# A change to a kernel

A Trainium2 kernel in raw Bass. Each change is traced through the code before it is run; then its result is given, and at the end why.

## The inputs

From the reference program:

~~~python
kernel_name = 'mk_prb_d2_jaxref_r8_4517a7'
~~~

The reference program's inputs, by name, type and shape:

~~~text
L0_attn_h: float32 [16, 256, 128]
L0_attn_Wqvk: float32 [128, 384]
L0_attn_Wo: float32 [128, 128]
L0_ffn_router_w: float32 [8, 128]
L0_ffn_router_b: float32 [8]
L0_ffn_W: float32 [8, 128, 256]
L0_ffn_V: float32 [8, 128, 256]
L0_ffn_W_out: float32 [8, 256, 128]
L1_attn_Wq: float32 [8, 16, 16]
L1_attn_Wk: float32 [8, 16, 16]
L1_attn_Wv: float32 [8, 16, 16]
L1_attn_W1: float32 [128, 128]
L1_attn_W2: float32 [128, 128]
L1_attn_gn_w: float32 [128]
L1_attn_gn_b: float32 [128]
L1_ffn_Wr: float32 [128, 8]
L1_ffn_br: float32 [8]
L1_ffn_W1: float32 [8, 128, 512]
L1_ffn_b1: float32 [8, 512]
L1_ffn_W2: float32 [8, 512, 128]
L1_ffn_b2: float32 [8, 128]
~~~

## The kernel

This version passes the check below. Parts that the changes do not touch are left out, as marked.

~~~python
from contextlib import ExitStack
import concourse.bass as bass
from concourse import mybir
F32 = mybir.dt.float32
F32R = mybir.dt.float32r
BF16 = mybir.dt.bfloat16
U32 = mybir.dt.uint32
ALU = mybir.AluOpType
ACT = mybir.ActivationFunctionType
AX = mybir.AxisListType
ds = bass.ds
P = 128
B, S, D = 16, 256, 128
N = B * S
NT = N // P
TB = S // P
EPS = 1e-5
H0, HD0 = 16, 8
H1, HD1 = 8, 16
E = 8
# ... lines 21 to 26 left out
CLEARS = 8
# ... lines 28 to 44 left out
PROJ1 = 2 * P + E
UNITS = E * FC
AHEAD = 3
def build(nc, a, out):
    ctx = ExitStack()
    with ctx:
        def sb(name, shape, dt=F32, where=ctx):
            return where.enter_context(nc.sbuf_tensor(name, shape, dt))
        def sem(name):
            return ctx.enter_context(nc.semaphore(name))
# ... lines 55 to 66 left out
        before = sb("before", [P, P], BF16)
        ones_h = sb("ones_h", [P, P], BF16)
        moments = sb("moments", [P, NT, 2])
        var = sb("var", [P, NT])
        std = sb("std", [P, NT])
        rstd = sb("rstd", [P, NT])
        shift = sb("shift", [P, NT])
        w1_raw = sb("w1_raw", [P, 2 * P + PROJ1])
        w1_qk = [sb(f"w1_qk_{i}", [P, 2 * P]) for i in ("hi", "lo")]
# ... lines 76 to 82 stand in the diff
        eps = sb("eps", [P, 1])
        warm = sb("warm", [P, 1])
        rb1_s = sb("rb1_s", [P, H1])
        gates = sb("gates", [P, NT, E])
        pick_p = sb("pick_p", [P, 2, NT])
        era = ExitStack()
        y_top = sb("y_top", [P, NT, D], where=era)
        v_all = sb("v_all", [P, NT, H0 + 1, HD0], where=era)
        logits0 = sb("logits0", [P, NT, E], where=era)
        w_q = sb("w_q", [P, P], where=era)
        w_k = sb("w_k", [P, P], where=era)
        w_vr = sb("w_vr", [P, D + E], where=era)
        rb0 = sb("rb0", [P, E], where=era)
        w_o = sb("w_o", [P, D], where=era)
# ... lines 97 to 141 left out
        era = ExitStack()
        x_hl = sb("x_hl", [P, 2, N], where=era)
        gT = sb("gT", [P, 2 * P], where=era)
        w1_h = sb("w1_h", [P, E, FH1], where=era)
        w1_l = sb("w1_l", [P, E, FH1], where=era)
        w_raw = sb("w_raw", [P, 2, FH1], where=era)
        w1_first = sb("w1_first", [P, FH1], where=era)
# ... lines 149 to 155 stand in the diff
            p1 = sb("p1", [P, NT, E], where=part)
            p1_s = sb("p1_s", [P, 3, NT], where=part)
            p1_x = sb("p1_x", [P, 2, NT, E], where=part)
# ... lines 159 to 165 stand in the diff
            with ExitStack() as sub:
                sc = sb("sc", [P, 2, 3, 512], where=sub)
                v1_ring = sb("v1_ring", [P, 2, TB, H1, HD1], where=sub)
                o1_ring = sb("o1_ring", [P, 2, S], where=sub)
                ret = sb("ret", [P, 4, TB, D], where=sub)
                sq = sb("sq", [P, 2, TB, D], where=sub)
                ss1, sd1, rs1 = (sb(n, [P, 2, TB, H1], where=sub) for n in ("ss1", "sd1", "rs1"))
                z = sb("z", [P, 2, TB, D], where=sub)
                zT = sb("zT", [P, 2, S], where=sub)
                at1_ring = sb("at1_ring", [P, 2, TB, D], where=sub)
        with ExitStack() as part:
            acc = sb("acc", [P, BLK], where=part)
# ... lines 178 to 184 left out
        ps = ctx.enter_context(nc.psum_tensor("ps", [P, 8, 512], F32))
        x_in = [sem(f"x_in{c}") for c in range(len(ARRIVE) - 1)]
        w_in, late_in, experts_in = sem("w_in"), sem("late_in"), sem("experts_in")
# ... lines 188 to 194 left out
        xn_ready = sem("xn_ready")
        xn_second = sem("xn_second")
        kept = [sem(f"kept{v}") for v in range(4)]
        tr_done = sem("tr_done")
# ... lines 199 to 220 left out
        x1_half = sem("x1_half")
        xh_put, xl_put = sem("xh_put"), sem("xl_put")
        p1_mm = sem("p1_mm")
# ... lines 224 to 230 stand in the diff
        ss_done, sd_done, z_a, z_b, z_done, zt_mm, zt_put = (
            sem(n) for n in ("ss_done", "sd_done", "z_a", "z_b", "z_done", "zt_mm", "zt_put"))
        gates_done, gt_mm, gt_put, gates_out = (
# ... lines 234 to 240 left out
        CREDIT = 2
        credits = [qk_res, qk_lo, v_mm, v_put, xl_put, qk1_scaled, qk1_res, qk1_lo, p1_mm, lg1_put]
        block = ctx.enter_context(nc.Block())
        def num(g): return g[0] * RING + g[1]
# ... lines 245 to 247 left out
        def known(g): return isinstance(g[0], int)
# ... lines 249 to 261 left out
        def half_ring(g, after):
            return (g[1] - after) // 2 % 2
# ... lines 264 to 271 left out
        def wait_kept(eng, times):
            for v in range(4):
                eng.wait_ge(kept[v], times * 16 * B // 4)
# ... lines 275 to 280 left out
        def r32(ap):
            return ap.bitcast(F32R)
        def run_sequences(eng, step, peel=0):
            for b in range(peel):
                step(b, b % 4)
            with eng.Fori(peel // 4, B // 4 - 1) as ii:
                for v in range(4):
                    step(ii * 4 + v, v)
            for b in range(B - 4, B):
                step(b, b % 4)
        def filled(b, v, each):
            return b // 4 * each if isinstance(b, int) else (b - v) * (each // 4)
        def more(b, k):
            return not isinstance(b, int) or b + k < B
        def ps_t1(u): return ps[:, u, 0:S]
        def ps_qk1(u): return ps[:, 2 + u, :]
        def ps_p1(u, t): return ps[:, 4 + 2 * u + t, 0:PROJ1]
        def p1_both(u): return ps[:, 4 + 2 * u:6 + 2 * u, 0:PROJ1]
# ... lines 299 to 302 left out
        ps_zt = ps[:, 7, S:2 * S]
# ... lines 304 to 323 left out
        def _(sp):
# ... lines 325 to 327 left out
            for dst, name in ((tables[:, :, :], "tables"), (rank_e[:, :, :], "rank_e"), (places[:, :], "places"), (w_o[:, :], "w_o"),
                              (w1_raw[:, :], "w1_raw"), (upto[:, :], "upto"), (w2_a[:, :], "w2_a"), (gn_w[:, :], "gn_w"),
                              (gn_b[:, :], "gn_b"), (rb1[:, :], "rb1"), (b2[:, :], "b2")):
                sp.dma_start(dst, a[name]).then_inc(late_in, 16)
            def keep_parts(b, v):
                sp.wait_ge(qk_lo, b + 1 + CREDIT)
                sp.dma_start(qk_parts[ds(b, 1)].rearrange("o c i p t -> p (o c i) t"), qk_p[:, v, :, :, :].rearrange("p c i t -> p (c i) t"))\
                  .then_inc(qk_stored[v], 16)
            def load_pair(b, half, r):
                rows = 3 * HD0
# ... lines 338 to 341 left out
                for j in range(3):
                    sp.dma_start(q_st[j * rows:(j + 1) * rows, r, :, :].rearrange("p h t -> p (h t)"), src).then_inc(stack_in[r], 16)
            def keep_xn(b, v):
                sp.wait_ge(xn_ready, (b + 1) * TB)
                sp.dma_start(x_rows[ds(b * S, S)].rearrange("(t p) d -> p t d", p=P), xn_ring[:, v, :, :]).then_inc(kept[v], 16)
# ... lines 347 to 380 left out
            def clear(c):
                rows = y_tok.rearrange("(p r) d -> p (r d)", p=P).rearrange("p (c n k) -> p c n k", c=CLEARS, k=512)
                sp.dma_start(rows[:, c], zero[:, :].unsqueeze(1).broadcast_to([P, 2 * N * D // P // CLEARS // 512, 512])).then_inc(cleared, 16)
# ... lines 384 to 408 left out
            sp.dma_start(gam[:, :, :], a["gam"]).then_inc(late_in, 16)
# ... lines 410 to 413 left out
            for u in range(2):
                load_raw("w1_e", u, u)
            def keep_parts1(b, v):
                sp.wait_ge(qk1_lo, b + 1 + CREDIT)
                sp.dma_start(qk_parts[ds(b, 1)].rearrange("o c i p t -> p (o c i) t"), qk1_p[:, v, :, :, :].rearrange("p c i t -> p (c i) t"))\
                  .then_inc(qk1_stored[v], 16)
            def keep_x(b, v):
                sp.wait_ge(xl_put, b + 1 + CREDIT)
                sp.dma_start(x_hl[:, :, ds(b * S, S)], xr[:, v, :, :]).then_inc(kept[v], 16)
            for b in range(2):
                keep_x(b, b)
            qk1_rows = qk_parts.rearrange("b c i (d h) t -> b c (i d) (h t)", d=HD1)
            def load_sequence(b, r, loaded):
                load_queries(b, r, loaded)
                load_keys(b, r, loaded)
            def load_queries(b, r, loaded):
                rows = 3 * HD1
                src = qk1_rows[ds(b, 1), 0].rearrange("o (i d) c -> (o d) i c", d=HD1)
                for j, parts in enumerate((3, 3, 2)):
                    sp.dma_start(q1_st[j * rows:j * rows + parts * HD1, ds(r, 1), :, :].rearrange("p o h t -> p (o h t)"),
                                 src[:, 0:parts, :]).then_inc(loaded, 16)
            def load_keys(b, r, loaded):
                rows = 3 * HD1
                for first, end, parts in ((0, 2, 3), (2, 3, 2)):
                    src = qk1_rows[ds(b, 1), 1, first * HD1:end * HD1].rearrange("o d c -> (o d) c")
                    n = (end - first) * HD1
                    sp.dma_start(k1_st[first * rows:first * rows + n * parts, ds(r, 1), :, :].rearrange("p o h t -> p (o h t)"),
                                 src.unsqueeze(1).broadcast_to([n, parts, H1 * S])).then_inc(loaded, 16)
            def keep1(b, v):
                if more(b, 2):
                    keep_x(b + 2, (v + 2) % 4)
                keep_parts1(b, v)
            for b in range(4):
                if b == 2:
                    for n in range(2):
                        sp.wait_ge(qk1_stored[n], 32)
                        load_sequence(n, n, stack1_in[n])
                keep1(b, b)
            load_first(0)
            with sp.Fori(1, B // 4 - 1) as ii:
                for v in range(4):
                    keep1(ii * 4 + v, v)
            for b in range(B - 4, B):
                keep1(b, b % 4)
                for n, after in ((2, B - 4), (3, B - 1)):
                    if b == after:
                        sp.wait_ge(qk1_stored[n], 32)
                        load_sequence(n, n, stack1_in[n])
            for v in range(4):
                sp.wait_ge(qk1_stored[v], 16 * (B // 4 + 1))
# ... lines 464 to 487 left out
            def load_gate(j, e):
                sp.dma_start(gate_b[:, e, :], gate_rows[e:e + 1, ds(j * BLK, BLK)].broadcast_to([P, BLK])).then_inc(gate_in[e], 16)
# ... lines 490 to 512 left out
        def _(pool):
            for s in credits:
                pool.sem_inc(s, CREDIT)
# ... lines 516 to 524 left out
            def low0(b, v):
                pool.wait_ge(qk_mid, b + 1)
                nc.gpsimd.tensor_tensor(qk_p[:, v, :, 2, :], qk_rest[:, v % 2, :, :], qk_p[:, v, :, 1, :], ALU.subtract).then_inc(qk_lo, 1)
            def middle_parts(b, v):
                pool.wait_ge(qk_res, b + 1 + CREDIT)
# ... lines 530 to 539 left out
            pool.wait_ge(v_put, B + CREDIT)
            for u in range(2):
                put_values(u, u)
            def mark_tiles():
                pool.wait_ge(tiles_marked, 1)
                nc.gpsimd.tensor_tensor(of_tile[:, :, 0, :], in_tile[:, :, :],
                                        places[:, P + 2 * NT:].unsqueeze(2).broadcast_to([P, 2 * NT, ST]), ALU.mult).then_inc(tiles_known, 1)
                nc.gpsimd.tensor_tensor(of_tile[:, :, 1, :], in_tile[:, :, :],
                                        places[:, P:P + 2 * NT].unsqueeze(2).broadcast_to([P, 2 * NT, ST]), ALU.mult).then_inc(tiles_known, 1)
            def collect(first, end):
                for c in range(first, end):
                    pool.indirect_dma_start(out=xg[:, c, :], out_offset=None, in_=x_rows,
                                            in_offset=bass.IndirectOffsetOnAxis(ap=tok_in[:, c:c + 1], axis=0)).then_inc(expert_rows, 16)
# ... lines 553 to 557 left out
            for b in range(B - 2):
# ... lines 559 to 565 left out
                if b in (2, 3):
                    collect((b - 2) * ST // 2, (b - 1) * ST // 2)
                if b == MIDDLE * RING // GPB0 - 1:
# ... lines 569 to 586 stand in the diff
                pool.wait_ge(first_in, e * 16 + 16)
                nc.gpsimd.tensor_tensor(w_raw[:, v, :], w_raw[:, v, :], w1_first[:, :], ALU.subtract).then_inc(centred, 1)
            for b in range(3, 5):
                values(b, b % 2)
            centre(0, 0)
            def step(b, u, e):
                if not isinstance(b, int) or b == 3:
                    pool.wait_ge(pv1_done, b * 2 + 2)
                    values(b + 2, u % 2)
                if more(b, -1) and (not isinstance(b, int) or b >= 1):
                    pool.wait_ge(z_a, b)
                    tiles = z[:, 1 - u % 2, :, :]
                    nc.gpsimd.tensor_tensor(tiles, tiles, gn_w[:, :].unsqueeze(1).broadcast_to([P, TB, D]), ALU.mult).then_inc(z_b, 1)
                    pool.wait_ge(z_b, b)
                    nc.gpsimd.tensor_tensor(tiles, tiles, sg[:, ds((b - 1) * TB, TB), :], ALU.add).then_inc(z_done, 1)
                if u % 2 == 1 and more(b, 1):
                    centre(e + 1, 1 - u // 2)
                if u % 2 == 0 and more(b, 0):
                    pool.wait_ge(w1_hi, e + 1)
                    nc.gpsimd.tensor_tensor(r32(w1_l[:, ds(e, 1), :].rearrange("p o f -> p (o f)")), w_raw[:, u // 2, :],
                                            w1_h[:, ds(e, 1), :].rearrange("p o f -> p (o f)"), ALU.subtract).then_inc(w1_lo, 1)
            def put_ones():
                nc.gpsimd.memset(x_hl[0:1, 0, :], 1.0).then_inc(ones_put, 1)
                nc.gpsimd.memset(x_hl[0:1, 1, :], 0.0).then_inc(ones_put, 1)
            def low_w2(e):
                pool.wait_ge(w2_hi, e + 1)
                nc.gpsimd.tensor_tensor(r32(w2_l[:, e, :]), w_raw[:, e % 2, :], w2_h[:, e, :], ALU.subtract).then_inc(w2_lo, 1)
# ... lines 614 to 617 left out
            with pool.Fori(1, 3) as ii:
                for u in range(4):
                    step(ii * 4 + u, u, ii * 2 + u // 2)
                    tiles = ds((ii * 4 + (u - 4)) * (NT // PARTS), NT // PARTS)
                    nc.gpsimd.tensor_tensor(order[:, tiles, :, :], order[:, tiles, :, :],
                                            p1[:, tiles, :].unsqueeze(2).broadcast_to([P, NT // PARTS, E, E]), ALU.mult).then_inc(gates_done, 1)
# ... lines 624 to 627 left out
            def add_expert(j, e):
                pool.wait_ge(yv, j * E + e + 1)
                if e:
                    if e > 1:
                        pool.wait_ge(summed, j * (E - 1) + e - 1)
                    nc.gpsimd.tensor_tensor(acc[:, :], acc[:, :], yt[:, e % 2, :], ALU.add).then_inc(summed, 1)
# ... lines 634 to 643 left out
        def _(act):
            for dst, name in ((ident[:, :], "ident"), (w_q[:, :], "w_q"), (w_k[:, :], "w_k"), (w_vr[:, :], "w_vr"), (rb0[:, :], "rb0")):
                act.dma_start(dst, a[name]).then_inc(w_in, 16)
            def deviation(b, v):
                act.wait_ge(moments_done, (b + 1) * TB)
                nc.scalar.activation(std[:, v * TB:(v + 1) * TB], mom0[:, v, :, 1], ACT.Sqrt, bias=eps[:, 0:1]).then_inc(std_ready, 1)
            def normalise0(b, v):
                act.wait_ge(rstd_ready, 2 * b + 2)
                for t in range(TB):
                    n = v * TB + t
                    nc.scalar.activation(xn_ring[:, v, t, :], x[:, ds(b * TB + t, 1), :].rearrange("p o c -> p (o c)"), ACT.Identity,
                                         bias=shift[:, n:n + 1], scale=rstd[:, n:n + 1]).then_inc(xn_ready, 1)
            def parts0(b, v):
# ... lines 657 to 660 left out
                act.wait_ge(qk_stored[v], filled(b, v, 16) + 16)
                nc.scalar.activation(qk_p[:, v, :, 0, :], ps_qk(u).rearrange("p (c t) -> p c t", c=2), ACT.Copy).then_inc(qk_hi, 1)
                act.wait_ge(v_mm, b + 1 + CREDIT)
                nc.scalar.activation(v_all[:, ds(b * TB, TB), :, :].rearrange("p t h d -> p t (h d)"),
                                     ps_v(u), ACT.Copy).then_inc(v_put, 1)
                if more(b, 3):
                    if not isinstance(b, int) or b >= 1:
                        act.wait_ge(tr_done, b)
                        act.wait_ge(kept[(v + 3) % 4], filled(b + 3, (v + 3) % 4, 16))
# ... lines 670 to 678 left out
            def negate_max(g):
# ... lines 680 to 682 left out
                nc.scalar.activation(m_neg[:, at(g, 4), :], ps_m, ACT.Copy, scale=-1.0).then_inc(mneg_done, 1)
            def evacuate(g):
# ... lines 685 to 687 left out
                nc.scalar.activation(o_ring[:, at(g, 2), :], ps_o, ACT.Copy).then_inc(o_evac, 1)
            def put_heads0(b, u):
# ... lines 690 to 692 left out
                nc.scalar.activation(wvn[:, u, :], ps_wv, ACT.Copy).then_inc(wvn_done, 1)
            wait_kept(act, 1)
            act.wait_ge(qk_lo, B + CREDIT)
# ... lines 696 to 713 left out
            def middle():
                for c in range(SLOTS // 512):
                    act.wait_ge(xgt_mm, c + 1)
                    nc.scalar.activation(xgT[:, c * 512:(c + 1) * 512], ps[:, c, :], ACT.Copy).then_inc(xgt_put, 1)
# ... lines 718 to 726 left out
            def put_down(e):
                act.wait_ge(down_mm, e + 1)
                nc.scalar.activation(y_sb[:, 2 * e:2 * e + 2, :].rearrange("p c d -> p (c d)"), ps[:, 4 + e % 2, 0:2 * D], ACT.Copy)\
                  .then_inc(y_put, 1)
            run_slots(act, G0, slot, middle, peel=2, tail=TAIL0)
            def deviation1(n, tiles):
# ... lines 733 to 747 stand in the diff
                act.wait_ge(kept[v], filled(b, v, 16) + 16 * B // 4)
                nc.scalar.activation(r32(xr[:, v, 0, :]), ps_t1(v % 2), ACT.Copy).then_inc(xh_put, 1)
# ... lines 750 to 768 stand in the diff
            normalise(1, 1)
            high_x(0, 0)
            normalise(2, 0)
            high_x(1, 1)
            def step1(b, v):
                parts(b, v)
                if isinstance(b, int) and b == 3:
# ... lines 776 to 782 stand in the diff
                if known_block(j) != 0 or m >= 4:
                    act.wait_ge(y_mm, n - 3)
                nc.scalar.activation(r32(f_h[:, m % 4, :]), ps[:, m % 4, :], ACT.Relu).then_inc(f_hi, 1)
            def put_heads(g):
                heads = ps_r1.rearrange("p (t h r) -> p t h r", t=TB, h=GH)[:, :, :, 0:HD1]
# ... lines 788 to 799 left out
                nc.scalar.activation(sq[:, u, :, g[1] % 2 * GH * HD1:(g[1] % 2 + 1) * GH * HD1]
                                     .rearrange("p t (h d) -> p t h d", h=GH), heads, ACT.Square).then_inc(ret_put, 1)
            def evacuate1(g):
                act.wait_ge(pv1_done, num(g) + 1)
                if past(g, 2):
# ... lines 805 to 810 stand in the diff
                    for v in range(3):
                        act.wait_ge(kept[v], 2 * 16 * B // 4)
                    act.wait_ge(qk1_lo, B + CREDIT)
                b = due(g, 5)
                if b is not None:
                    act.wait_ge(ss_done, b + 1)
                    if past(g, 9):
                        act.wait_ge(rden_done, b - 1)
                    nc.scalar.activation(sd1[:, half_ring(g, 5), :, :], ss1[:, half_ring(g, 5), :, :], ACT.Sqrt,
                                         bias=eps[:, 0:1], scale=1.0 / HD1).then_inc(sd_done, 1)
                if within(g, G1):
# ... lines 822 to 824 left out
                    nc.scalar.activation(sc[:, u, 2, :], ps_sc(u, 2), ACT.Copy).then_inc(copied, 1)
# ... lines 826 to 831 left out
                if b is not None:
# ... lines 833 to 835 left out
                    nc.scalar.activation(at1_ring[:, half_ring(g, 8), :, :].rearrange("p t c -> p (t c)"), ps_at1, ACT.Copy).then_inc(at_put, 1)
                if known(g) and num(g) == GATES:
                    act.wait_ge(gt_mm, 1)
                    nc.scalar.activation(gT[:, :], ps_at1, ACT.Copy).then_inc(gt_put, 1)
                if past(g, 2) and within(plus(g, -2), G1):
                    put_heads(plus(g, -2))
                b = due(g, 7)
                if b is not None:
# ... lines 844 to 850 stand in the diff
                    nc.scalar.activation(r32(w1_h[:, ds(e, 1), :].rearrange("p o f -> p (o f)")), w_raw[:, v, :], ACT.Copy).then_inc(w1_hi, 1)
                if known(g) and 0 <= num(g) - G1 - 2 < AHEAD:
                    hidden_unit(0, num(g) - G1 - 2)
# ... lines 854 to 859 left out
        def _(dve):
# ... lines 861 to 866 left out
            def scale_of(b, v):
                some = slice(v * TB, (v + 1) * TB)
                dve.wait_ge(std_ready, b + 1)
                if not isinstance(b, int) or b >= 4:
                    dve.wait_ge(xn_ready, b * TB - 3 * TB)
                nc.vector.reciprocal(rstd[:, some], std[:, some]).then_inc(rstd_ready, 1)
                dve.wait_ge(rstd_ready, 2 * b + 1)
                nc.vector.scalar_tensor_tensor(out=shift[:, some], in0=mom0[:, v, :, 0], scalar=-1.0, in1=rstd[:, some],
                                               op0=ALU.mult, op1=ALU.mult).then_inc(rstd_ready, 1)
            def turn_x(b, u):
                dve.wait_ge(tr_done, b + 1)
# ... lines 878 to 884 left out
            def parts0(b, v):
# ... lines 886 to 899 left out
                if isinstance(b, int) and b == B - 4:
                    dve.wait_ge(late_in, 11 * 16)
# ... lines 902 to 916 left out
            step = [0]
            def then(instruction):
                step[0] += 1
                instruction.then_inc(routed, 1)
                dve.wait_ge(routed, step[0])
            by_expert = [P, NT, E]
            dve.wait_ge(v_put, B + CREDIT)
# ... lines 924 to 933 left out
            def pick_first(c):
# ... lines 935 to 938 left out
                if c:
                    nc.vector.tensor_tensor(chosen[:, :, :], picked[:, 0, :, :], picked[:, 1, :, :], ALU.add).then_inc(counted, 1)
# ... lines 941 to 1062 left out
            def divide(g):
# ... lines 1064 to 1070 left out
                nc.vector.tensor_tensor(wv_tok[:, u, :, k * GH * HD0:(k + 1) * GH * HD0].rearrange("p t (h d) -> p t h d", h=GH),
                                        heads[:, :, :, 0:HD0], rden[:, at(g, 2), :, :].unsqueeze(3).broadcast_to([P, TB, GH, HD0]), ALU.mult).then_inc(wv_put, 1)
            def add_attention(b):
# ... lines 1074 to 1077 left out
                nc.vector.tensor_tensor(tiles, tiles, ps_wv.rearrange("p (t c) -> p t c", t=TB), ALU.add).then_inc(x_attn, 1)
            def add_expert(k, u, c):
# ... lines 1080 to 1085 left out
                for v in range(NT // 8):
                    tile = ds(k * (NT // 8) + v, 1)
                    row = x[:, tile, :].rearrange("p o c -> p (o c)")
                    nc.vector.scalar_tensor_tensor(out=row, in0=(y_top, y_more)[c][:, tile, :].rearrange("p o c -> p (o c)"),
                                                   scalar=pick_p[:, c, tile], in1=row, op0=ALU.mult, op1=ALU.add).then_inc(x1_half, 1)
# ... lines 1091 to 1096 left out
            def middle():
                for e in range(E):
# ... lines 1099 to 1101 left out
                    nc.vector.tensor_tensor(act_t[:, :, :].rearrange("p c t -> p (c t)"), ps[:, 2 + e % 2, :],
                                            act_s[:, :, :].rearrange("p c t -> p (c t)"), ALU.mult).then_inc(gate_s, 1)
# ... lines 1104 to 1106 left out
                    nc.vector.tensor_tensor(act_g[:, e % 2, :, :].rearrange("p c t -> p (c t)"), ps[:, e % 2, :],
                                            act_t[:, :, :].rearrange("p c t -> p (c t)"), ALU.mult).then_inc(gated, 1)
# ... lines 1109 to 1112 left out
                    if e == 4:
                        split_layer1(w1_p, w1_raw[:, 2 * P:])
            run_slots(dve, G0, slot, middle, peel=2, tail=TAIL0)
            def shift_of(n, tiles):
                dve.wait_ge(std_ready, B + n)
                nc.vector.reciprocal(rstd[:, tiles], std[:, tiles]).then_inc(rstd_ready, 1)
                dve.wait_ge(rstd_ready, 2 * B + 2 * n - 1)
# ... lines 1120 to 1158 stand in the diff
                parts(b, v)
                if isinstance(b, int) and b == 3:
                    shift_of(2, LATE)
            run_sequences(dve, step1, peel=4)
            rest1(B - 1, 3)
            dve.wait_ge(qk1_res, B + CREDIT)
            def slot(g, late=False):
                u = at(g, 2)
                if known(g) and num(g) == 1:
                    for v in range(2):
                        dve.wait_ge(kept[v], 2 * 16 * B // 4)
                if within(g, G1):
                    dve.wait_ge(s1_done, num(g) + 1)
                    if past(g, 2):
                        dve.wait_ge(pv1_done, num(g) - 1)
                    nc.vector.tensor_tensor(sc[:, u, 0:2, :].rearrange("p c (h t) -> p (c h) t", h=GH),
                                            ps[:, 3 * u:3 * u + 2, :].rearrange("p c (h t) -> p (c h) t", h=GH),
                                            upto[:, :].unsqueeze(1).broadcast_to([P, 2 * GH, P]), ALU.mult).then_inc(masked, 1)
                b, v = due(g, 4), half_ring(g, 4)
# ... lines 1178 to 1184 left out
                if b is not None:
# ... lines 1186 to 1191 left out
                    nc.vector.tensor_tensor(z[:, v, :, :].rearrange("p t (h d) -> p t h d", h=H1),
                                            ret[:, (g[1] - 5) // 2 % 4, :, :].rearrange("p t (h d) -> p t h d", h=H1),
                                            rs1[:, v, :, :].unsqueeze(3).broadcast_to([P, TB, H1, HD1]), ALU.mult).then_inc(z_a, 1)
                b, v = due(g, 8), half_ring(g, 8)
                if b is not None:
                    dve.wait_ge(at_put, b + 1)
                    tiles = x[:, ds(b * TB, TB), :]
                    nc.vector.tensor_tensor(tiles, tiles, at1_ring[:, v, :, :], ALU.add).then_inc(x_attn, 1)
# ... lines 1200 to 1214 left out
                    split_unit(0, 0)
                if known(g) and num(g) == G1 + 5:
                    split_unit(0, 1)
# ... lines 1218 to 1223 stand in the diff
            def normalise_probs():
                dve.wait_ge(pick_e, 2)
                then(nc.vector.tensor_reduce(p1_s[:, 1, :], p1_x[:, 1, :, :], AX.X, ALU.add))
                then(nc.vector.reciprocal(p1_s[:, 2, :], p1_s[:, 1, :]))
                then(nc.vector.tensor_tensor(p1[:, :, :], p1_x[:, 1, :, :], p1_s[:, 2, :].unsqueeze(2).broadcast_to(by_expert), ALU.mult))
            def split_weights(e):
                dve.wait_ge(raw_in[e % 2], E // 2 * 16 + e // 2 * 16 + 16)
                nc.vector.tensor_copy(r32(w2_h[:, e, :]), w_raw[:, e % 2, :]).then_inc(w2_hi, 1)
            def split_unit(j, m):
                n = j * UNITS + m
                dve.wait_ge(f_hi, n + 1)
                nc.vector.scalar_tensor_tensor(out=r32(f_l[:, m % 4, :]), in0=ps[:, m % 4, :], scalar=0.0, in1=f_h[:, m % 4, :],
                                               op0=ALU.max, op1=ALU.subtract).then_inc(f_lo, 1)
# ... lines 1237 to 1248 left out
            def keep_experts():
# ... lines 1250 to 1252 left out
                nc.vector.tensor_tensor(gates[:, :, :], up_to, p1[:, :, :], ALU.mult).then_inc(gates_done, 1)
            run_slots(dve, G1, slot, tail=TAIL1)
            def gate_expert(j, e):
# ... lines 1256 to 1264 left out
                nc.vector.scalar_tensor_tensor(out=acc[:, :] if e == 0 else yt[:, e % 2, :], in0=ps[:, 4 + e % 2, :], scalar=b2[:, e:e + 1],
                                               in1=gate_b[:, e, :], op0=ALU.add, op1=ALU.mult).then_inc(yv, 1)
            def finish(j):
                dve.wait_ge(acc_turned, j + 1)
                tiles = x[:, ds(j * TPB, TPB), :]
                nc.vector.tensor_tensor(tiles, tiles, ps[:, 6, :].rearrange("p (t c) -> p t c", t=TPB), ALU.add).then_inc(x2_done, 1)
# ... lines 1271 to 1287 left out
            nc.vector.tensor_tensor(acc[:, :], acc[:, :], yt[:, (E - 1) % 2, :], ALU.add).then_inc(summed, 1)
            finish(NB - 1)
        @block.tensor
        def _(pe):
            def transposes0(b, v):
                pe.wait_ge(xn_ready, (b + 1) * TB)
                for t in range(TB):
                    last = nc.tensor.transpose(ps_t(v % 2)[:, t * P:(t + 1) * P], xn_ring[:, v, t, :], ident[:, :])
                last.then_inc(tr_done, 1)
# ... lines 1297 to 1475 left out
                        up(e + 1)
                    down(e)
                pe.wait_ge(y_put, E)
# ... lines 1479 to 1486 stand in the diff
                last.then_inc(tr_done, 1)
            def three(dst, lhs, rhs):
                for k, (i, j) in enumerate(((0, 0), (1, 0), (0, 1))):
                    last = nc.tensor.matmul(dst, r32(lhs[i]), r32(rhs[j]), start=(k == 0), stop=(k == 2))
                return last
            def products(b, v):
# ... lines 1493 to 1499 stand in the diff
                pe.wait_ge(lg1_put, b + 1)
                for t in range(TB):
                    last = three(ps_p1(u, t), [x_[:, t * P:(t + 1) * P] for x_ in rhs], [w[:, :] for w in w1_p])
                last.then_inc(p1_mm, 1)
            pe.wait_ge(consts_ready, 7)
            transposes(0, 0)
            transposes(1, 1)
            def step(b, v):
                products(b, v)
                if more(b, 2):
                    transposes(b + 2, v % 2)
            run_sequences(pe, step, peel=4)
            def scores1(g):
                r, u = at(g, RING), at(g, 2)
                qs, ks = (st[:, r // 2, u * GH:(u + 1) * GH, :] for st in (q1_st, k1_st))
                if r % 2 == 0:
                    pe.wait_ge(stack1_in[r // 2], div(g, RING) * 80 + 80)
                if past(g, 2):
                    pe.wait_ge(masked, num(g) - 1)
                    pe.wait_ge(copied, num(g) - 1)
                for c, (k, q) in enumerate(((1, 1), (0, 0), (0, 1))):
                    for h in range(GH):
# ... lines 1522 to 1524 left out
            def weigh1(g, projected=None):
# ... lines 1526 to 1528 left out
                if known(g) and num(g) == 0:
                    pe.wait_ge(lg1_put, B + CREDIT)
# ... lines 1531 to 1537 stand in the diff
                    pe.wait_ge(at_put, projected + 1)
                for h in range(GH):
                    nc.tensor.matmul(ps_o1[32 * h:32 * h + HD1, :].rearrange("p (c t) -> p c t", c=2), value(0, half * GH + h),
                                     sc[:, at(g, 2), 1:3, h * P:(h + 1) * P], start=True, stop=False, skip_group_check=True)
                for h in range(GH):
                    last = nc.tensor.matmul(ps_o1[32 * h:32 * h + HD1, P:S], value(1, half * GH + h),
                                            sc[:, at(g, 2), 0, h * P:(h + 1) * P], start=False, stop=True, skip_group_check=True)
# ... lines 1545 to 1552 left out
            pe.wait_ge(lg1_put, B + CREDIT)
            def hidden(j, m):
# ... lines 1555 to 1563 left out
                three(ps[:, m % 4, :], [w[:, e, c * P:(c + 1) * P] for w in (w1_h, w1_l)],
                      [x_hl[:, i, ds(j * BLK, BLK)] for i in range(2)]).then_inc(h_mm, 1)
            def slot(g, late=False):
# ... lines 1567 to 1574 left out
                if b is not None:
                    pe.wait_ge(o1_evac, G1 if not within(plus(g, -2), G1) else num(g) - 1)
                    pe.wait_ge(zt_put, b + 1)
# ... lines 1578 to 1604 left out
                if b is not None:
                    pe.wait_ge(zt_put, b + 1)
# ... lines 1607 to 1652 left out
def prepare(inputs, np):
# ... lines 1654 to 1662 left out
    gam = np.stack([np.tile(gamma[:, None] ** k, (HD1, 1)) for k in (place[None, :], -place[None, :])], axis=1)
    def rows(v):
        return np.ascontiguousarray(np.broadcast_to(v, (P,) + v.shape))
    def by_depth(w, heads):
        return np.ascontiguousarray(w.reshape(P, heads, -1).transpose(0, 2, 1).reshape(P, P))
    def diagonal(w):
        m = np.zeros((H1, HD1, H1, HD1), np.float32)
        for h in range(H1):
            m[h, :, h, :] = w[h]
        return m.reshape(P, P)
    qvk = i["L0_attn_Wqvk"]
    return {
# ... lines 1675 to 1679 left out
        "w_k": by_depth(qvk[:, 2 * D:3 * D], H0),
        "w_vr": np.concatenate([qvk[:, D:2 * D], i["L0_ffn_router_w"].T], axis=1),
        "w_o": i["L0_attn_Wo"],
        "rb0": rows(i["L0_ffn_router_b"]),
        "places": np.concatenate([rows(at), rows(np.arange(2 * NT)), at[:, None] + 1], axis=1).astype(np.float32),
        "rank_e": rows(np.stack([ex, E - ex]).astype(np.float32)),
# ... lines 1686 to 1695 stand in the diff
        "w1_first": np.concatenate([np.zeros((1, E, FH1), np.float32), np.broadcast_to(i["L1_ffn_W1"][:, 0], (P - 1, E, FH1))], axis=0),
        "w2_e": np.ascontiguousarray(i["L1_ffn_W2"].reshape(E, FC, P, D).transpose(2, 0, 1, 3).reshape(P, E, FC * D)),
        "b2": np.ascontiguousarray(i["L1_ffn_b2"].T),
    }
~~~

## The check

Each version is built for the chip and then run in the instruction-level simulator with its race detector on. The run must end, and the outputs must be finite and agree with the reference within bounds. A version can fail by a data race, a semaphore race, a deadlock, NaN or inf, wrong values, a read of memory that it has not written, or a refusal by the build. The simulator fills memory that was never written with NaN and refuses most reads of bytes that still belong to an earlier tile. The race detector takes semaphore waits and drains, with what follows from them, as order. Queue order serves between TensorE's matmuls and transposes, except in the row-tile case below; on another engine it does not order a compute instruction's write after an earlier compute instruction's read, whatever the distance. It also counts as data races, when nothing orders them, two engines on one PSUM bank and 32-partition quadrant, reads included; two matmuls from different row tiles of one tiling mode into one bank and quadrant; and two Pool instructions in which different Q7 cores both read or both write the same 16 partitions, the cores being counted from each operand's start partition. A wait on an engine's compute instruction covers its earlier compute instructions. Most reads of SBUF or PSUM bytes last written under another tensor's name are refused, padding included.

## Change 1, to the kernel above

~~~diff
--- before.py
+++ after.py
@@ -76,7 +76,7 @@
         w1_p = [sb(f"w1_p_{i}", [P, PROJ1]) for i in ("hi", "lo")]
         w2_a = sb("w2_a", [P, D])
         gn_w = sb("gn_w", [P, D])
-        gn_b = sb("gn_b", [P, D])
+        gn_b = sb("gn_b", [P, 1])
         rb1 = sb("rb1", [P, E])
         b2 = sb("b2", [P, E])
         rank_e = sb("rank_e", [P, 2, E])
@@ -149,7 +149,7 @@
         with ExitStack() as part:
             logits1 = sb("logits1", [P, NT, E], where=part)
             gam = sb("gam", [P, 2, S], where=part)
-            v1 = sb("v1", [P, NT, H1, HD1], where=part)
+            v1 = sb("v1", [P, NT, D + E], where=part)
             sg = sb("sg", [P, NT, D], where=part)
             q1_st = sb("q1_st", [P, PAIRS, H1, S], BF16, where=part)
             k1_st = sb("k1_st", [P, PAIRS, H1, S], BF16, where=part)
@@ -159,7 +159,6 @@
             order = sb("order", [P, NT, E, E], where=part)
             with ExitStack() as sub:
                 xn1_ring = sb("xn1_ring", [P, 2, TB, D], where=sub)
-                qk1_s = sb("qk1_s", [P, 2, 2, S], where=sub)
                 xr = sb("xr", [P, 4, 2, S], where=sub)
                 qk1_rest = sb("qk1_rest", [P, 2, 2, S], where=sub)
                 qk1_p = sb("qk1_p", [P, 4, 2, 3, S], BF16, where=sub)
@@ -224,7 +223,7 @@
         qk1_mm, qk1_scaled, qk1_hi, qk1_res, qk1_mid, qk1_lo = (
             sem(n) for n in ("qk1_mm", "qk1_scaled", "qk1_hi", "qk1_res", "qk1_mid", "qk1_lo"))
         qk1_stored = [sem(f"qk1_stored{v}") for v in range(4)]
-        sg_put, lg1_put, sg_done = (sem(n) for n in ("sg_put", "lg1_put", "sg_done"))
+        sg_put, lg1_put = sem("sg_put"), sem("lg1_put")
         stack1_in = [sem(f"stack1_in{r}") for r in range(PAIRS)]
         s1_done, masked, copied, v1_here, pv1_done, o1_evac, turned1, ret_put = (
             sem(n) for n in ("s1_done", "masked", "copied", "v1_here", "pv1_done", "o1_evac", "turned1", "ret_put"))
@@ -569,18 +568,20 @@
                     pool.wait_ge(cleared, CLEARS * 16)
                     for e in range(E):
                         give_back(e)
-            def last_parts(b, v):
-                u = v % 2
+            def low1(b, v):
                 pool.wait_ge(qk1_mid, b + 1)
-                nc.gpsimd.tensor_tensor(qk1_p[:, v, :, 2, :], qk1_rest[:, u, :, :], qk1_p[:, v, :, 1, :], ALU.subtract).then_inc(qk1_lo, 1)
-                pool.wait_ge(sg_put, b + 1)
-                nc.gpsimd.tensor_tensor(sg[:, ds(b * TB, TB), :], sg[:, ds(b * TB, TB), :],
-                                        gn_b[:, :].unsqueeze(1).broadcast_to([P, TB, D]), ALU.add).then_inc(sg_done, 1)
-            run_sequences(pool, last_parts)
+                nc.gpsimd.tensor_tensor(qk1_p[:, v, :, 2, :], qk1_rest[:, v % 2, :, :], qk1_p[:, v, :, 1, :], ALU.subtract).then_inc(qk1_lo, 1)
+            def middle_parts1(b, v):
+                pool.wait_ge(qk1_res, b + 1 + CREDIT)
+                if not isinstance(b, int) or b >= 1:
+                    low1(b - 1, (v - 1) % 4)
+                nc.gpsimd.tensor_copy(qk1_p[:, v, :, 1, :], qk1_rest[:, v % 2, :, :]).then_inc(qk1_mid, 1)
+            run_sequences(pool, middle_parts1, peel=4)
+            low1(B - 1, 3)
             def values(b, u):
-                nc.gpsimd.tensor_copy(v1_ring[:, u, :, :, :], v1[:, ds(b * TB, TB), :, :]).then_inc(v1_here, 1)
+                nc.gpsimd.tensor_copy(v1_ring[:, u, :, :, :].rearrange("p t h d -> p t (h d)"), v1[:, ds(b * TB, TB), 0:D]).then_inc(v1_here, 1)
             pool.wait_ge(lg1_put, B + CREDIT)
-            pool.wait_ge(sg_done, B)
+            pool.wait_ge(sg_put, B)
             wait_kept(pool, 2)
             def centre(e, v):
                 pool.wait_ge(raw_in[v], e // 2 * 16 + 16 if isinstance(e, int) else (e - v) * 8 + 16)
@@ -733,15 +734,13 @@
                 act.wait_ge(var_ready, n)
                 nc.scalar.activation(std[:, tiles], var[:, tiles], ACT.Sqrt).then_inc(std_ready, 1)
             deviation1(1, EARLY)
-            def middle_parts1(b, v):
-                act.wait_ge(qk1_res, b + 1 + CREDIT)
-                nc.scalar.activation(qk1_p[:, v, :, 1, :], qk1_rest[:, v % 2, :, :], ACT.Copy).then_inc(qk1_mid, 1)
             def normalise(b, u):
                 if not isinstance(b, int) or b >= 7:
                     act.wait_ge(rstd_ready, 2 * B + 4)
-                t = b * TB + 1
-                nc.scalar.activation(xn1_ring[:, u, 1, :], x[:, ds(t, 1), :].rearrange("p o c -> p (o c)"), ACT.Identity,
-                                     bias=shift[:, ds(t, 1)], scale=rstd[:, ds(t, 1)]).then_inc(xn_second, 1)
+                for t in range(TB):
+                    n = b * TB + t
+                    nc.scalar.activation(xn1_ring[:, u, t, :], x[:, ds(n, 1), :].rearrange("p o c -> p (o c)"), ACT.Identity,
+                                         bias=shift[:, ds(n, 1)], scale=rstd[:, ds(n, 1)]).then_inc(xn_second, 1)
             def high_x(b, v):
                 act.wait_ge(tr_done, B + b + 1)
                 act.wait_ge(p1_mm, b + 1)
@@ -750,19 +749,17 @@
             def parts(b, v):
                 u = v % 2
                 act.wait_ge(p1_mm, b + 1 + CREDIT)
-                nc.scalar.activation(sg[:, ds(b * TB, TB), :], p1_both(u)[:, :, D:2 * D], ACT.Silu).then_inc(sg_put, 1)
+                nc.scalar.activation(sg[:, ds(b * TB, TB), :], p1_both(u)[:, :, D + E:PROJ1], ACT.Silu).then_inc(sg_put, 1)
                 if isinstance(b, int) and b == 3:
                     deviation1(2, LATE)
                 act.wait_ge(qk1_scaled, b + 1 + CREDIT)
                 act.wait_ge(qk1_stored[v], filled(b, v, 16) + 16)
-                nc.scalar.activation(qk1_p[:, v, :, 0, :], qk1_s[:, u, :, :], ACT.Copy).then_inc(qk1_hi, 1)
+                nc.scalar.activation(qk1_p[:, v, :, 0, :], ps_qk1(u).rearrange("p (c t) -> p c t", c=2), ACT.Copy).then_inc(qk1_hi, 1)
                 if more(b, 2):
                     high_x(b + 2, (v + 2) % 4)
                 if more(b, 3):
                     act.wait_ge(tr_done, B + b + 2)
                     normalise(b + 3, 1 - u)
-                if not isinstance(b, int) or b >= 1:
-                    middle_parts1(b - 1, (v - 1) % 4)
             act.wait_ge(rstd_ready, 2 * B + 2)
             act.wait_ge(wo_mm, B)
             normalise(0, 0)
@@ -776,7 +773,6 @@
                     act.wait_ge(std_ready, B + 2)
                     nc.scalar.activation(warm[:, :], std[:, 0:1], ACT.Silu)
             run_sequences(act, step1, peel=4)
-            middle_parts1(B - 1, 3)
             def hidden_unit(j, m):
                 n = j * UNITS + m
                 act.wait_ge(h_mm, n + 1)
@@ -805,6 +801,7 @@
                     act.wait_ge(turned1, num(g) - 1)
                 nc.scalar.activation(o1_ring[:, at(g, 2), :], ps_o1, ACT.Copy).then_inc(o1_evac, 1)
             act.wait_ge(lg1_put, B + CREDIT)
+            act.wait_ge(late_in, 11 * 16)
             def slot(g, late=False):
                 u = at(g, 2)
                 if known(g) and num(g) == 1:
@@ -844,7 +841,7 @@
                     act.wait_ge(zt_mm, b + 1)
                     if past(g, 11):
                         act.wait_ge(wo_mm, B + b - 1)
-                    nc.scalar.activation(zT[:, half_ring(g, 7), :], ps_zt, ACT.Copy).then_inc(zt_put, 1)
+                    nc.scalar.activation(zT[:, half_ring(g, 7), :], ps_zt, ACT.Identity, bias=gn_b[:, 0:1]).then_inc(zt_put, 1)
                 if g[1] % 4 == 2 and within(g, G1):
                     e, v = div(g, 4), g[1] // 4 % 2
                     act.wait_ge(centred, e + 1)
@@ -1120,39 +1117,26 @@
                 nc.vector.scalar_tensor_tensor(out=shift[:, tiles], in0=moments[:, tiles, 0], scalar=-1.0, in1=rstd[:, tiles],
                                                op0=ALU.mult, op1=ALU.mult).then_inc(rstd_ready, 1)
             shift_of(1, EARLY)
-            def normalise(b, u):
-                t = b * TB
-                nc.vector.tensor_scalar(xn1_ring[:, u, 0, :], x[:, ds(t, 1), :].rearrange("p o c -> p (o c)"),
-                                        moments[:, ds(t, 1), 0], rstd[:, ds(t, 1)], ALU.subtract, ALU.mult).then_inc(xn_ready, 1)
             def low_x(b, v):
                 dve.wait_ge(xh_put, b + 1)
                 nc.vector.tensor_tensor(r32(xr[:, v, 1, :]), ps_t1(v % 2), xr[:, v, 0, :], ALU.subtract).then_inc(xl_put, 1)
             dve.wait_ge(wo_mm, B)
-            normalise(0, 0)
-            normalise(1, 1)
-            dve.wait_ge(tr_done, B + 1)
-            normalise(2, 0)
             low_x(0, 0)
             low_x(1, 1)
             dve.wait_ge(late_in, 12 * 16)
             def rest1(b, v):
                 dve.wait_ge(qk1_hi, b + 1)
                 dve.wait_ge(qk1_lo, b + 1)
-                nc.vector.tensor_tensor(qk1_rest[:, v % 2, :, :], qk1_s[:, v % 2, :, :], qk1_p[:, v, :, 0, :], ALU.subtract).then_inc(qk1_res, 1)
+                nc.vector.tensor_tensor(qk1_rest[:, v % 2, :, :], ps_qk1(v % 2).rearrange("p (c t) -> p c t", c=2), qk1_p[:, v, :, 0, :], ALU.subtract).then_inc(qk1_res, 1)
             def parts(b, v):
                 u = v % 2
                 dve.wait_ge(qk1_mm, b + 1)
-                dve.wait_ge(qk1_res, b + 1)
-                nc.vector.tensor_tensor(qk1_s[:, u, :, :], ps_qk1(u).rearrange("p (c t) -> p c t", c=2), gam[:, :, :], ALU.mult).then_inc(qk1_scaled, 1)
+                scaled = ps_qk1(u).rearrange("p (c t) -> p c t", c=2)
+                nc.vector.tensor_tensor(scaled, scaled, gam[:, :, :], ALU.mult).then_inc(qk1_scaled, 1)
                 if not isinstance(b, int) or b >= 1:
                     rest1(b - 1, (v - 1) % 4)
                 dve.wait_ge(sg_put, b + 1)
-                nc.vector.tensor_copy(v1[:, ds(b * TB, TB), :, :].rearrange("p t h d -> p t (h d)"), p1_both(u)[:, :, 0:D])
-                nc.vector.tensor_tensor(logits1[:, ds(b * TB, TB), :], p1_both(u)[:, :, 2 * D:PROJ1],
-                                        rb1[:, :].unsqueeze(1).broadcast_to([P, TB, E]), ALU.add).then_inc(lg1_put, 1)
-                if more(b, 3):
-                    dve.wait_ge(tr_done, B + b + 2)
-                    normalise(b + 3, 1 - u)
+                nc.vector.tensor_copy(v1[:, ds(b * TB, TB), :], p1_both(u)[:, :, 0:D + E]).then_inc(lg1_put, 1)
                 if more(b, 2):
                     low_x(b + 2, (v + 2) % 4)
             def step1(b, v):
@@ -1218,6 +1202,7 @@
                     split_weights(1)
             def less_max():
                 dve.wait_ge(lg1_put, B + CREDIT)
+                then(nc.vector.tensor_tensor(logits1[:, :, :], v1[:, :, D:D + E], rb1[:, :].unsqueeze(1).broadcast_to(by_expert), ALU.add))
                 then(nc.vector.tensor_reduce(p1_s[:, 0, :], logits1[:, :, :], AX.X, ALU.max))
                 nc.vector.tensor_tensor(p1_x[:, 0, :, :], logits1[:, :, :], p1_s[:, 0, :].unsqueeze(2).broadcast_to(by_expert), ALU.subtract)\
                     .then_inc(pick_d, 1)
@@ -1479,8 +1464,7 @@
             run_slots(pe, G0, slot, middle, peel=2, tail=TAIL0)
             pe.wait_ge(x_attn, B)
             def transposes(b, u):
-                pe.wait_ge(xn_ready, B * TB + b + 1)
-                pe.wait_ge(xn_second, b + 1)
+                pe.wait_ge(xn_second, (b + 1) * TB)
                 pe.wait_ge(xl_put, b + 1)
                 for t in range(TB):
                     last = nc.tensor.transpose(ps_t1(u)[:, t * P:(t + 1) * P], xn1_ring[:, u, t, :], ident[:, :])
@@ -1493,7 +1477,7 @@
                 u = v % 2
                 pe.wait_ge(xl_put, b + 1 + CREDIT)
                 rhs = [xr[:, v, i, :] for i in range(2)]
-                pe.wait_ge(qk1_scaled, b + 1)
+                pe.wait_ge(qk1_res, b + 1)
                 for c in range(2):
                     last = three(ps_qk1(u)[:, c * S:(c + 1) * S], [w[:, c * P:(c + 1) * P] for w in w1_qk], rhs)
                 last.then_inc(qk1_mm, 1)
@@ -1531,7 +1515,7 @@
                 if not known(g):
                     pe.wait_ge(v1_here, div(g, 2) - 2)
                 def value(t, h):
-                    return v1[:, num(g) // 2 * TB + t, h, :] if known(g) else v1_ring[:, u, t, h, :]
+                    return v1[:, num(g) // 2 * TB + t, h * HD1:(h + 1) * HD1] if known(g) else v1_ring[:, u, t, h, :]
                 if past(g, 1):
                     pe.wait_ge(o1_evac, num(g))
                 if projected is not None:
@@ -1686,10 +1670,10 @@
         "w_up": np.ascontiguousarray(np.stack([i["L0_ffn_W"], i["L0_ffn_V"]], axis=1).transpose(2, 0, 1, 3)),
         "w_dn": np.ascontiguousarray(i["L0_ffn_W_out"].reshape(E, 2, P, D).transpose(2, 0, 1, 3)),
         "w1_raw": np.concatenate([by_depth(diagonal(i["L1_attn_Wq"]), H1), by_depth(diagonal(i["L1_attn_Wk"]), H1),
-                                  diagonal(i["L1_attn_Wv"]), i["L1_attn_W1"], i["L1_ffn_Wr"]], axis=1),
+                                  diagonal(i["L1_attn_Wv"]), i["L1_ffn_Wr"], i["L1_attn_W1"]], axis=1),
         "w2_a": i["L1_attn_W2"],
         "gn_w": rows(i["L1_attn_gn_w"]),
-        "gn_b": rows(i["L1_attn_gn_b"]),
+        "gn_b": np.ascontiguousarray(i["L1_attn_gn_b"][:, None]),
         "rb1": rows(i["L1_ffn_br"]),
         "gam": gam.astype(np.float32),
         "w1_e": np.concatenate([i["L1_ffn_b1"][None], i["L1_ffn_W1"].transpose(1, 0, 2)[1:]], axis=0),
~~~

### Trace

1. The diff, hunk by hunk.
 - `gn_b` [P, D] becomes [P, 1].
 - `v1` becomes [P, NT, D + E].
 - `qk1_s` leaves the first `sub`.
 - `sg_done` goes.
 - Pool: `last_parts` becomes `low1`/`middle_parts1`; `values` reads `v1[..., 0:D]`; the wait moves to `sg_put`.
 - ACT: it loses `middle_parts1`, normalises both tiles, takes Silu from columns D+E on, and forms `qk1_hi` from PSUM banks 2 and 3. A `late_in` wait is added, and `zT` gets a bias.
 - DVE: its normalise goes, scaling is in place in PSUM, `rest1` reads PSUM, and one copy fills `v1`. `less_max` forms `logits1`.
 - PE: transposes wait on `xn_second`, products on `qk1_res`, and `value` is re-indexed.
 - Host: columns are reordered and `gn_b` becomes a column.

2. Does the bias move keep the values? Before, `gn_b` was added to `sg`, which was added to z before the transpose. Now `zT` = transpose + `gn_b[:, 0:1]`, where partitions are channels. The sum is the same. The [P, 1] DMA is item 9 of 11 on `late_in`. ACT waits `lg1_put` B+2 first, which follows the DVE wait for 12*16, so all loads have landed. This closes.

3. Column order: Wv 0:128, Wr 128:136, W1 136:264. Silu takes D+E = 136 to PROJ1 = 264, the copy takes 0:136, and `less_max` adds `rb1` to 128:136. `value` uses h*16:(h+1)*16, at most 128. These are consistent.

4. Can scaling in place in PSUM collide? Bank 2+u is written by PE, then `qk1_mm` leads to the DVE multiply (one PSUM input, fp32 output), `qk1_scaled` to the ACT read, `qk1_hi` to the `rest1` read, and `qk1_res` to PE.
 - PE products(b) wait `qk1_res` >= b+1. With CREDIT 2 that means rest1(b-2) is finished: b=2 needs 3, which is rest1(0).
 - Middle trip b=8 needs 9, rest1(6), the same bank.
 - ACT's read for b precedes `qk1_hi`, which rest1(b) awaits. Every pair is chained.

5. Pool ring. middle_parts1(b) waits `qk1_res` b+3, i.e. rest1(b); low1(b-1) waits `qk1_mid` b. rest1(b) waits `qk1_lo` b+1, i.e. low1(b-2), so slot b%2 is free. ACT's `qk1_stored` wait precedes `qk1_hi`, so the `qk1_p` slot is also free for the middle part. No cycle appears: rest1(15) needs low1(13), which needs middle(13), which needs rest1(13).

6. `xn1_ring`: normalise(b+3) follows `tr_done` B+b+2, i.e. transposes(b+1), the same slot. normalise(2,0) follows high_x(0,0), which waits `tr_done` B+1. PE waits `xn_second` (b+1)*2: 2, 4, ..., 32. The counts match two increments per sequence.

7. Space: `v1` grows 1024 bytes and `gn_b` shrinks 508. The first `sub` falls from 30720 to 26624 bytes; the second is about 29056. The peak does not grow.

8. Removing `qk1_s` moves what follows it, and the second `sub` reuses the same base. Offsets inside the first `sub`:
 - before: xn1_ring 0–2048, qk1_s 2048–6144, xr 6144–14336, qk1_rest 14336–18432, qk1_p after that;
 - after: xn1_ring 0–2048, xr 2048–10240, qk1_rest 10240–14336, qk1_p 14336–26624.
 
 The second `sub` is unchanged: sc 0–12288 (sc[:,0] 0–6144, sc[:,1] 6144–12288), v1_ring 12288–14336, o1_ring 14336–16384. Do the waits at the reuse still fit?

9. DVE `slot`, num(g) = 0, writes `sc[:, 0, 0:2]` = 0–4096. Formerly that lay over xn1_ring and half of qk1_s. Now 2048–4096 is `xr[:, 0]`, read by the DMA `keep_x(12, 0)` into `x_hl`. DVE's wait `dve.wait_ge(kept[v], 2 * 16 * B // 4)` stands under `num(g) == 1`, for v in 0 and 1, one slot after this write. At num 0 the printed wait is `s1_done` >= 1. PE's scores1(0) waits `stack1_in[0]` 80, whose loads are issued at b == 2 of the SP loop, before keep_x(12).

10. At num(g) = 1 DVE writes `sc[:, 1, 0:2]` = 6144–10240, now `xr[:, 2]` and `xr[:, 3]`, read by keep_x(14) and keep_x(15). DVE waited only for kept[0] and kept[1], which fitted the old place of xr[:, 0:2]. `high_x` has the last other ACT `kept` wait, and its value for b=14 is filled 48 + 64 = 112, which covers keep_x(10), not keep_x(14). The full count would be 128. Nothing printed orders those DMA reads before the DVE write. The Trainium skill on DMA says only the full completion semaphore shows that a DMA has finished, so SP's issue order alone gives nothing here.

11. ACT at num 0 writes `sc[:, 0, 2]` = 4096–6144, now `xr[:, 1]`, read by keep_x(13). Its kept waits are likewise under num 1. At num 1 its `sc[:, 1, 2]` = 10240–12288 lies over `qk1_rest[:, 0]`; its wait `qk1_lo` B+CREDIT covers low1(14), so that one closes.

12. Pool: low1(15, 3) reads `qk1_rest[:, 1]` = 12288–14336, now exactly v1_ring. Then `values(3, 1)` and `values(4, 0)` write there. Waits between:
 - `lg1_put` 18 implies rest1(14), which implies low1(12);
 - `sg_put` 16 does not involve low1(15);
 - `wait_kept(pool, 2)` reaches keep_x(15), which SP issues in keep1(13) after keep_parts1(12), implying low1(12).
 
 None covers low1(15). Pool queue order does not order a write after an earlier read under the stated check. In the old layout v1_ring lay over xr, for which `wait_kept` was the right wait.

13. Weighing: data flow, column order, PSUM chains and counts hold. The shifted overlay leaves several write-after-read pairs unordered. The earliest are on the Pool (low1(15) against values) and the DVE write of `sc` at slot 1 against the keep_x DMAs. Depending on seams in the left-out lines one pair might be covered, but the Pool pair is fully printed. The forecast is a report of a data race, ahead of any value comparison.

Verdict before the run: it fails with a data race (chance of passing: 6 in 100).

### Result

The version failed with a data race.

~~~text
PsumBankConflict: PSUM bank conflict (core 0): PE WRITE(ps) and the earlier Activation READ(ps) both use PSUM bank 3, partitions 0-31, and nothing orders them: the earlier instruction is Activation instruction #397 and engine PE is only synchronized with Activation instructions through #396.
Prior Instruction I-2937 : ACT Activation wait:S[qk1_stored3]>=64 out=[dt.bfloat16@qk1_p_set+4608:[[6144, 128], [768, 2], [1, 256]]] in=[dt.float32@ps_set+1536:[[4096, 128], [1, 512]], 0, 1, 0] func=ActivationFunctionType.Copy  update:S[qk1_hi]++1
Current Instruction I-8779 :  PE Matmult out=[dt.float32@ps_set+1536:[[4096, 128], [1, 128]]] in=[dt.bfloat16@q1_st_set+1152:[[8192, 128], [1, 128]], dt.bfloat16@k1_st_set+1152:[[8192, 128], [1, 128]]] start_tensor_calc=True stop_tensor_calc=True tile_size=(128, 128) tile_position=(0, 0) 
~~~

## Trying a fix

PE writes bank 3 in `scores1` of slot 1, and nothing orders that write after Activation #397, which reads it. That read waits for `qk1_stored3` >= 64, hence it is `qk1_hi` for sequence 15, now fed from `ps_qk1(1)`. PE's `lg1_put` wait for B + CREDIT reaches only the preceding Silu, likely #396, through `sg_put`. `rest1(15)` comes after that last `lg1_put` and reads the bank too. Replacing `qk1_s` by in-place scaling set this off. PE must await `qk1_res` = 18 before the slots; this covers both readers. Steps 9 to 12 name further missing waits from the shifted overlay: `sc` against `xr`, `v1_ring` against `qk1_rest`. Moreover `o1_ring` now covers `qk1_p[:, 0]`, which `keep_parts1(12)` reads. Waits at the first new writes order these.

~~~diff
--- before.py
+++ after.py
@@ -583,4 +583,5 @@
             pool.wait_ge(lg1_put, B + CREDIT)
             pool.wait_ge(sg_put, B)
+            pool.wait_ge(qk1_lo, B + CREDIT)
             wait_kept(pool, 2)
             def centre(e, v):
@@ -805,7 +806,8 @@
             def slot(g, late=False):
                 u = at(g, 2)
-                if known(g) and num(g) == 1:
-                    for v in range(3):
+                if known(g) and num(g) == 0:
+                    for v in range(4):
                         act.wait_ge(kept[v], 2 * 16 * B // 4)
+                        act.wait_ge(qk1_stored[v], 16 * (B // 4 + 1))
                     act.wait_ge(qk1_lo, B + CREDIT)
                 b = due(g, 5)
@@ -1149,6 +1151,6 @@
             def slot(g, late=False):
                 u = at(g, 2)
-                if known(g) and num(g) == 1:
-                    for v in range(2):
+                if known(g) and num(g) == 0:
+                    for v in range(4):
                         dve.wait_ge(kept[v], 2 * 16 * B // 4)
                 if within(g, G1):
@@ -1536,4 +1538,5 @@
                 last.then_inc(turned1, 1)
             pe.wait_ge(lg1_put, B + CREDIT)
+            pe.wait_ge(qk1_res, B + CREDIT)
             def hidden(j, m):
                 if m >= UNITS:
~~~

`qk1_res` 18 is `rest1(15)`, itself after `qk1_hi` 16, so bank 3 is free for PE. The final counts are 18 for `qk1_lo`, 128 for each `kept` and 80 for each `qk1_stored`; none of them depends on an attention slot, so no deadlock is expected. No space is added. The remaining risk is the 1024-byte growth of `v1`, which shifts the overlay of the next `part`, whose tensors are largely left out. Passing is more likely than not. Chance of passing: 72 in 100.

The patched version passed the check.

The run confirms that the patched version passes the check; it was not run on a chip. The `qk1_res` wait cures the fault. "PE must await `qk1_res` = 18 before the slots" is false: number 1 alone needs 18 (the line of `ps_sc` is left out, and number 0 is taken to end at bank 2), since `lg1_put` already covers `rest1(14)` for number 0, so the overlap of `scores1` number 0 with `rest1(15)` is given up. "Waits at the first new writes order these" is not exact: the ACT and DVE waits stand at number 0, while DVE first writes over `xr[:, 2]` and `xr[:, 3]` at number 1. The Pool, ACT and DVE waits were not tested alone.

## Why change 1 failed

The deciding rule is the check's: two engines on one PSUM bank and quadrant need an order, reads included. In the old kernel only DVE read `ps_qk1`, in the `qk1_scaled` multiply, which precedes `lg1_put` in each sequence. The matmul also overwrites columns that the copy reads. The Trainium skill's PSUM page reports `PSUM_COLLISION` and wrong reads on trn2 when accesses overlap in time (no chip run is shown).

The trace in hindsight. Right outcome, wrong cause: steps 8 to 13 rest the forecast on SBUF overlays, and the message names PSUM bank 3. Step 4, "Every pair is chained", is false: it followed `ps_qk1` only to the next `products` and not to `scores1`. Step 13, "PSUM chains and counts hold", is false for the same reason.

The byte offsets and semaphore counts of steps 7 to 12 recount correctly. By the printed lines low1(15) against values(3, 1), and `sc` against `xr`, are likely further races. No run shows them: the first run stopped at the bank conflict, and the patched version already had waits for both.

To carry over. When a change adds a reader to a PSUM bank or makes its last read later, follow that bank and its quadrants past its own loop to the next access by another engine, read or write, and check that some chain of waits orders it after the final sequence's last reader on each engine.
